# A change to a kernel

A Trainium2 kernel in raw Bass. Each change is traced through the code before it is run; then its result is given, and at the end why.

## The inputs

From the reference program:

~~~python
kernel_name = 'mk_conv_seq_d2_conv_nchw256_r4_4a30dc'
~~~

The reference program's inputs, by name, type and shape:

~~~text
x: float32 [8, 64, 32, 32]
L0_conv_ln1_scale: float32 [64]
L0_conv_ln1_bias: float32 [64]
L0_conv_w_qkv: float32 [64, 192]
L0_conv_b_qkv: float32 [192]
L0_conv_w_proj: float32 [64, 64]
L0_conv_b_proj: float32 [64]
L0_conv_rel_bias_table: float32 [225, 8]
L0_conv_ln2_scale: float32 [64]
L0_conv_ln2_bias: float32 [64]
L0_conv_w_mlp1: float32 [64, 256]
L0_conv_b_mlp1: float32 [256]
L0_conv_w_mlp2: float32 [256, 64]
L0_conv_b_mlp2: float32 [64]
L1_conv_pw1_w: float32 [64, 64]
L1_conv_pw1_b: float32 [64]
L1_conv_fc1_w: float32 [128, 64]
L1_conv_fc1_b: float32 [128]
L1_conv_fc2_w: float32 [64, 128]
L1_conv_fc2_b: float32 [64]
L1_conv_off_w: float32 [6, 64]
L1_conv_off_b: float32 [6]
L1_conv_dw3: float32 [64, 1, 3, 3]
L1_conv_dw5: float32 [64, 1, 5, 5]
L1_conv_dw7: float32 [64, 1, 7, 7]
L1_conv_pw_w: float32 [64, 192]
L1_conv_pw_b: float32 [64]
~~~

## The kernel

This version passes the check below. Parts that the changes do not touch are left out, as marked.

~~~python
import numpy as np
import concourse.bass as bass
from concourse import mybir
from contextlib import ExitStack
B, C, H, W = 8, 64, 32, 32
WS, NH, HD = 8, 8, 8
NB4 = B // 2
PIX = H * W
COLS = NB4 * PIX
G = 512
NG = COLS // G
NW = G // (WS * WS)
T = WS * WS
HIDDEN = 4 * C
KS = C // 2
KERNELS = (3, 5, 7)
TAP = 7
PAD = TAP // 2
PATCH = WS * (2 * WS - 1)
PW = W + 2 * PAD
PIMG = PW * (H + 2 * PAD)
SHIFTS = 128 // KS
NKT = (TAP + 1) // SHIFTS * TAP
SIMG = PW * (PIMG // PW - (SHIFTS - 1))
NTAP = NKT * 2
GATES = ((0, NB4 // 2), (NB4 // 2, NB4 // 2))
EPS1 = 1e-5
SCALE = float(HD) ** -0.5
# ... lines 29 to 41 left out
_CONST = {
# ... lines 43 to 56 left out
_AT, _n = {}, 0
for _k, _v in _CONST.items():
    _AT[_k] = (_n, _n + _v.shape[1])
    _n += _v.shape[1]
NCONST = _n
NFIRST = _AT["average"][1]
_WEIGHTS = {"vec": 16, "proj_w": 128, "mlp2_w": 2 * C, "pw1_w": 128, "fc1_w": 2 * C, "fc2_w": C, "off_w": 6,
            "off_bias": 6, "fc2_bias": C, "fuse_w": 3 * C, "taps": 3 * NTAP}
_RAW = {"qkv": 3 * 128, "proj": 128, "mlp1": 2 * HIDDEN}
def _columns(sizes):
    at, n = {}, 0
    for name, size in sizes.items():
        at[name] = (n, n + size)
        n += size
    return at, n
_WAT, NWEIGHT = _columns(_WEIGHTS)
_RAT, NRAW = _columns(_RAW)
def _constants():
    return np.ascontiguousarray(np.concatenate([np.asarray(v, np.float32) for v in _CONST.values()], axis=1))
def conv_seq_kernel(nc, d, out):
    F32, F32R = mybir.dt.float32, mybir.dt.float32r
    ALU, ACT, AX = mybir.AluOpType, mybir.ActivationFunctionType, mybir.AxisListType
    ctx = ExitStack()
    with ctx:
        attention_memory = ExitStack()
        def sb(name, shape, dt=F32, stack=ctx):
            return stack.enter_context(nc.sbuf_tensor(name, shape, dt))
        def sem(name):
            return ctx.enter_context(nc.semaphore(name))
        consts = sb("consts", [128, NCONST])
        def const(name):
            a, b = _AT[name]
            return consts[:, a:b]
        x = sb("x", [128, COLS])
        x1 = sb("x1", [128, COLS])
        x2 = x
        normed2 = sb("normed2", [128, COLS])
        weights = sb("weights", [128, NWEIGHT])
        def weight(name):
            a, b = _WAT[name]
            return weights[:, a:b]
        vec = weight("vec")
# ... lines 99 to 102 left out
        taps = weight("taps").rearrange("p (m t) -> p m t", t=NTAP)
        fc2_bias, off_bias = weight("fc2_bias")[0:B], weight("off_bias")
        qkv_w = sb("qkv_w", [128, 3, 128])
        mlp1_w = sb("mlp1_w", [128, 2, HIDDEN])
        qkv_bias = sb("qkv_bias", [128, 3])
        q_bias = sb("q_bias", [128, 1])
        proj_bias = sb("proj_bias", [128, 1])
# ... lines 110 to 113 left out
        square, logvar = square_logvar[:, 0, :], square_logvar[:, 1, :]
        square_logvar2 = sb("square_logvar2", [128, 2, G])
        square2, logvar2 = square_logvar2[:, 0, :], square_logvar2[:, 1, :]
# ... lines 117 to 123 left out
        def at(name, shape, dt=F32):
            return sb(name, shape, dt, attention_memory)
        q_heads = at("q_heads", [128, 2, NW, NH, T])
# ... lines 127 to 135 left out
        q, k, normed, rstd = (at(n, [128, G]) for n in ("q", "k", "normed", "rstd"))
        attended, projected, rstd2 = (at(n, [128, G]) for n in ("attended", "projected", "rstd2"))
        inv_sum = at("inv_sum", [128, 4 * T])
        raw = probs[:].rearrange("p w n -> p (w n)")[:, 0:NRAW]
        qkv_raw, proj_raw, mlp1_raw = (raw[:, a:b] for a, b in _RAT.values())
        qkv_raw = qkv_raw.rearrange("p (i o) -> p i o", i=3)
        mlp1_raw = mlp1_raw.rearrange("p (b f) -> p b f", b=2)
        attention_memory.close()
        images = sb("images", [128, 2, NB4, PIMG], F32R)
        shifted = sb("shifted", [128, 2, 2, SIMG], F32R)
        conv_w0 = sb("conv_w0", [128, 2, NKT, 128], F32R)
        before_v = 4 * NW * NH * T + 4 * NW * 128 + 3 * NH * T + 128
        small = sb("small", [128, before_v - 2 * NB4 * PIMG - 4 * SIMG - 2 * NKT * 128])
        hidden = sb("hidden", [128, 2, 4, G])
        conv_w1 = sb("conv_w1", [128, 2, NKT, 128], F32R)
        conv_w = (conv_w0, conv_w1)
        whole_w = sb("whole_w", [128, 2, NKT, 128])
        product5 = sb("product5", [128, 2, 5 * 2, C])
        product3 = sb("product3", [128, 2, 3 * 2, C])
        tap_w = small[:, 0:3 * B * NTAP].rearrange("p (m b t) -> p m b t", m=3, b=B)
        ones = small[:, 3 * B * NTAP:3 * B * NTAP + 128]
        def gate_memory(space, nb):
            n, a0, out = 2 * nb, 0, {}
            for name, shape in (("off_products", (n, 6)), ("greater", (n, C)), ("equal", (n, C)), ("diag", (n, C)),
                                ("score_rep", (SHIFTS, KS)), ("live", (3, n, NTAP)), ("score_row", (C,)), ("offset", (n, 6)),
                                ("gain", (n, 6)), ("shift", (n, 6)), ("pooled", (2, nb)), ("fc1_out", (n,)), ("score_col", (n,)), ("rank", (n,))):
                size = int(np.prod(shape))
                dims = " ".join("abc"[:len(shape)])
                out[name] = space[:, a0:a0 + size].rearrange(f"p ({dims}) -> p {dims}", **dict(zip("abc", shape)))
                a0 += size
            return out
        gates = (gate_memory(whole_w[:, 1].rearrange("p t o -> p (t o)"), GATES[0][1]), gate_memory(x1[:], GATES[1][1]))
        psum = ctx.enter_context(nc.psum_tensor("psum", [128, 8, 512], F32))
        NORM, MISC0, MISC1, MAX0, PROB0, PV = 0, 1, 2, 3, 5, 7
        S = {n: sem(n) for n in (
            "zeroed", "eps_set", "center_in", "consts_in", "x_first", "x_rest", "qkv_in", "raw_in", "weights_in", "rel_in",
            "pe_qkv_bias", "dv_qkv_bias", "qkv_ready", "pe_biases", "weights_ready", "dv_rel_high", "rel_ready",
            "pe_xc", "pe_var", "pe_q", "pe_k", "pe_v", "pe_max", "pe_maxt", "pe_scores", "pe_pv", "pe_proj", "pe_xc2", "pe_var2",
            "ac_sq", "ac_log", "ac_rstd", "ac_q", "ac_k", "ac_v", "ac_probs", "ac_proj", "ac_sq2", "ac_log2", "ac_rstd2",
            "dv_normed", "dv_qb", "dv_kh", "dv_kb", "po_qh", "dv_max", "dv_maxt", "dv_minus", "dv_inv", "dv_att", "dv_x1", "dv_normed2",
# ... lines 176 to 179 left out
        HIDDEN0, MLP, PW1, GATE, CONV0 = 3, 1, (7, 2), 0, 3
        def x_view(g, s):
            base = g * G + s * (G // 2)
            return x[:, bass.ds(base, G // 2)].rearrange("p (a w b) -> p w a b", a=WS, b=WS)
        def stripe(t, s):
            return t[:, s * (G // 2):(s + 1) * (G // 2)].rearrange("p (w a b) -> p w a b", a=WS, b=WS)
# ... lines 186 to 196 left out
            tap = tap.rearrange("p b (h x) -> p (b h) x", h=NKT // TAP)[:, :, 2 * o:2 * (TAP - o)]
            return tap.unsqueeze(3).to_broadcast(shape), fuse_w[:, m, :].unsqueeze(1).unsqueeze(1).to_broadcast(shape)
        GATE_STEPS, GATE_PE, GATE_ACT = 19, 3, 4
        block = ctx.enter_context(nc.Block())
        @block.sync
        def _(sp):
            def load_x(b4, columns, done):
                for bh in range(2):
                    sp.dma_start(x[bh * C:(bh + 1) * C, b4 * PIX + columns.start:b4 * PIX + columns.stop],
                                 d["x"][bh * NB4 + b4, :, columns]).then_inc(done, 16)
            load_x(0, slice(0, G), S["x_first"])
            sp.dma_start(consts[:, NFIRST:], d["consts"][:, NFIRST:]).then_inc(S["consts_in"], 16)
            side = 2 * WS - 1
            run = ((WS - 1) * side + WS) * NH
            for n, name in enumerate(("rel_flipped", "rel_table")):
                src = bass.AP(d[name].tensor, d[name].offset, [[side * NH, WS], [NH, WS], [1, run]])
                sp.dma_start(rel_raw[:, n, :, :].rearrange("p f h -> p (f h)")[:, 0:run], src).then_inc(S["rel_in"], 16)
            load_x(0, slice(G, PIX), S["x_rest"])
            for b4 in range(1, NB4):
                load_x(b4, slice(0, PIX), S["x_rest"])
            def copy_images(b4, bh):
                sp.wait_ge(S["po_images"], NB4 + 2 * b4 + 2)
                for r in range(SHIFTS):
                    src = images[bh * C:bh * C + KS, :, bass.ds(b4, 1), r * PW:r * PW + SIMG].rearrange("p l b f -> p (l b) f")
                    sp.dma_start(shifted[r * KS:(r + 1) * KS, bh, :, :].bitcast(F32), src.bitcast(F32)).then_inc(S[f"shift_in{bh}"], 16)
            def store(b4, bh):
                sp.wait_ge(S["dv_result"], 2 * b4 + bh + 1)
                sp.dma_start(out[bass.ds(bh * NB4 + b4, 1), :, :].rearrange("b c f -> (b c) f"),
                             x2[bh * C:(bh + 1) * C, bass.ds(b4 * PIX, PIX)]).then_inc(S["out_done"], 16)
            copy_images(0, 0)
            copy_images(0, 1)
            with sp.Fori(0, NB4 - 1) as i:
                for bh in range(2):
                    sp.wait_ge(S["pe_conv"], 2 * i + bh + 1)
                    copy_images(i + 1, bh)
                    store(i, bh)
            for bh in range(2):
                store(NB4 - 1, bh)
            sp.wait_ge(S["out_done"], 16 * B)
        @block.gpsimd
        def _(pool):
            pool.memset(q_blocks[:].bitcast(F32), 0.0).then_inc(S["zeroed"], 1)
            for t in (v_blocks[:], k_blocks[:], gaps[:]):
                pool.memset(t, 0.0).then_inc(S["zeroed"], 1)
            pool.memset(ones8[:], 1.0).then_inc(S["zeroed"], 1)
            def q_head(n, par):
                if not (isinstance(n, int) and n < 2):
                    pool.wait_ge(S["pe_scores"], NW * (n - 1))
                pool.wait_ge(S["ac_q"], n + 1)
                shape = [128, NW // 2, NH, T]
                for s in range(2):
                    r = slice(s * NW // 2, (s + 1) * NW // 2)
                    some = q[:].rearrange("p (w t) -> p w t", t=T)[:, r]
                    pool.tensor_tensor(q_heads[:, par, r], some.unsqueeze(2).to_broadcast(shape),
                                       const("head_of_channel").unsqueeze(1).unsqueeze(3).to_broadcast(shape),
                                       ALU.mult).then_inc(S["po_qh"], 1)
            pool.wait_ge(S["consts_in"], 16)
            q_head(0, 0)
            q_head(1, 1)
            with pool.Fori(0, NG // 2 - 1) as i:
                q_head(2 * i + 2, 0)
                q_head(2 * i + 3, 1)
            pool.wait_ge(S["pe_scores"], NW * NG)
            for b4 in range(NB4):
                for part in range(2):
                    ins = pool.memset(images[:, part, b4, :].bitcast(F32), 0.0)
                ins.then_inc(S["po_images"], 1)
            pool.wait_ge(S["pe_pv"], 2 * NG)
            pool.memset(ones, 1.0).then_inc(S["zeroed"], 1)
            def low_image(n, b4, half):
                pool.wait_ge(S["ac_relu"], n + 1)
                pool.tensor_tensor(image_rows(1, n, b4, half), relu_out[:, half, :].rearrange("p (y x) -> p y x", x=W),
                                   image_rows(0, n, b4, half).bitcast(F32), ALU.subtract).then_inc(S["po_images"], 1)
            def products(b4, bh):
                u = 2 * b4 + bh
                if u >= 2:
                    pool.wait_ge(S["low_weights"], u - 1)
                pool.tensor_tensor(taps_window(whole_w[:, bh], 2), *factors(b4, bh, 2), ALU.mult).then_inc(S["po_product"], 1)
                if u > 0:
                    pool.wait_ge(S["dv_whole"], u)
                pool.tensor_tensor(product3[:], *factors(b4, bh, 0), ALU.mult).then_inc(S["po_product"], 1)
# ... lines 278 to 283 left out
                    low_image(2 * b4 + half, b4, half)
            low_image(NG - 4, NB4 - 2, 0)
            pool.wait_ge(S["gate_dve"], GATE_STEPS)
            products(0, 0)
            low_image(NG - 3, NB4 - 2, 1)
            products(0, 1)
            low_image(NG - 2, NB4 - 1, 0)
# ... lines 291 to 300 left out
        NBLOCKS, NZERO = 3, 6
        @block.scalar
        def _(act):
            act.dma_start(consts[:, 0:NFIRST], d["consts"][:, 0:NFIRST]).then_inc(S["center_in"], 16)
            act.dma_start(vec, d["weights"][:, 0:_WAT["vec"][1]]).then_inc(S["qkv_in"], 16)
            nqkv = _RAT["qkv"][1]
            act.dma_start(raw[:, 0:nqkv], d["raw"][:, 0:nqkv]).then_inc(S["qkv_in"], 16)
            act.dma_start(raw[:, nqkv:], d["raw"][:, nqkv:]).then_inc(S["raw_in"], 16)
            act.dma_start(weights[:, _WAT["vec"][1]:], d["weights"][:, _WAT["vec"][1]:]).then_inc(S["weights_in"], 16)
            def square_of_centered(n):
                act.wait_ge(S["pe_xc"], n + 1)
                act.activation(square, psum[:, NORM, :], ACT.Square).then_inc(S["ac_sq"], 1)
            def inverse_deviation(n):
                act.wait_ge(S["pe_var"], n + 1)
                act.activation(logvar, psum[:, MISC0, :], ACT.Ln, bias=eps[:, 0:1]).then_inc(S["ac_log"], 1)
                act.wait_ge(S["ac_log"], n + 1)
                act.activation(rstd[:], logvar, ACT.Exp, scale=-0.5).then_inc(S["ac_rstd"], 1)
            def evacuate_qkv(n, par):
                act.wait_ge(S["pe_q"], n + 1)
                if not (isinstance(n, int) and n == 0):
                    act.wait_ge(S["po_qh"], 2 * n)
                act.activation(q[:], psum[:, MISC0, :], ACT.Identity, bias=q_bias[:, 0:1], scale=SCALE).then_inc(S["ac_q"], 1)
                act.wait_ge(S["pe_k"], n + 1)
                act.activation(k[:], psum[:, MISC1, :], ACT.Identity, bias=qkv_bias[:, 1:2]).then_inc(S["ac_k"], 1)
                act.wait_ge(S["pe_v"], n + 1)
                vb = v_blocks[:, par, :].rearrange("p (w two h e) -> p w two h e", two=2, h=NH, e=32)
                vp = psum[:, MAX0 + 1, :].rearrange("p (w b h e) -> p w b h e", b=2, h=NH, e=HD)
                for odd in range(2):
                    for bh in range(2):
                        act.copy(vb[bh * C:(bh + 1) * C, :, odd, :, bh * HD:(bh + 1) * HD],
                                 vp[odd * T:(odd + 1) * T, :, bh, :, :]).then_inc(S["ac_v"], 1)
            def exponentials(g, w):
                act.wait_ge(S["pe_scores"], NW * g + w + 1)
                act.activation(probs[:, w, :], psum[:, PROB0 + w % 2, :], ACT.Exp).then_inc(S["ac_probs"], 1)
            def evacuate_projection(c):
                act.wait_ge(S["pe_proj"], c + 1)
                act.activation(projected[:], psum[:, MISC1, :], ACT.Identity, bias=proj_bias[:, 0:1]).then_inc(S["ac_proj"], 1)
            def square_of_centered2(c):
                act.wait_ge(S["pe_xc2"], c + 1)
                act.activation(square2, psum[:, NORM, :], ACT.Square).then_inc(S["ac_sq2"], 1)
            def inverse_deviation2(c):
                act.wait_ge(S["pe_var2"], c + 1)
                act.activation(logvar2, psum[:, MISC1, :], ACT.Ln, bias=eps[:, 0:1]).then_inc(S["ac_log2"], 1)
                act.wait_ge(S["ac_log2"], c + 1)
                act.activation(rstd2[:], logvar2, ACT.Exp, scale=-0.5).then_inc(S["ac_rstd2"], 1)
            def step(g, nxt, prev, par):
                if nxt is not None:
                    square_of_centered(nxt)
                exponentials(g, 0)
                exponentials(g, 1)
                if nxt is not None:
                    inverse_deviation(nxt)
                exponentials(g, 2)
                if prev is not None:
                    evacuate_projection(prev)
                exponentials(g, 3)
                if nxt is not None:
                    evacuate_qkv(nxt, 1 - par)
                exponentials(g, 4)
                if prev is not None:
                    square_of_centered2(prev)
                exponentials(g, 5)
                if prev is not None:
                    inverse_deviation2(prev)
                exponentials(g, 6)
                exponentials(g, 7)
            act.add_instruction(mybir.InstLoadActFuncSet(name=nc.get_next_instruction_name(), engine=mybir.EngineType.Activation, act_func_set_id=6))
            square_of_centered(0)
            act.wait_ge(S["eps_set"], 1)
            inverse_deviation(0)
            act.wait_ge(S["qkv_ready"], 1)
            act.wait_ge(S["zeroed"], NBLOCKS)
            evacuate_qkv(0, 0)
            act.wait_ge(S["weights_ready"], 1)
            step(0, 1, None, 0)
            with act.Fori(0, NG // 2 - 1) as i:
                step(2 * i + 1, 2 * i + 2, 2 * i, 1)
                step(2 * i + 2, 2 * i + 3, 2 * i + 1, 0)
            step(NG - 1, None, NG - 2, 1)
            def gelu(n, par, blocks=range(4)):
                for m in blocks:
                    act.wait_ge(S["pe_mlp1"], 4 * n + m + 1)
                    act.activation(hidden[:, par, m, :], psum[:, HIDDEN0 + m, :], ACT.Gelu,
                                   bias=mlp1_bias[:, m % 2:m % 2 + 1]).then_inc(S["ac_gelu"], 1)
# ... lines 385 to 404 left out
            def high_weights(u, bh):
                act.wait_ge(S["dv_whole"], u + 1)
                if not (isinstance(u, int) and u < 2):
                    act.wait_ge(S["pe_conv"], u - 1)
                act.copy(conv_w[bh][:, 0], whole_w[:, bh]).then_inc(S["ac_high"], 1)
            gelu(0, 0)
            evacuate_projection(NG - 1)
            act.wait_ge(S["pe_pv"], 2 * NG)
            gelu(1, 1, range(0, 2))
            square_of_centered2(NG - 1)
            gelu(1, 1, range(2, 4))
# ... lines 416 to 439 left out
                    high_weights(2 * b4 + bh, bh)
        @block.tensor
        def _(pe):
            def centered(n):
                for s in range(2):
                    ins = pe.matmul(psum[:, NORM, s * 256:(s + 1) * 256], const("center"), x_view(n, s), start=True, stop=True)
                ins.then_inc(S["pe_xc"], 1)
            def variance(n, first=False):
                pe.wait_ge(S["ac_sq"], n + 1)
                if not first:
                    pe.wait_ge(S["dv_maxt"], n)
                pe.matmul(psum[:, MISC0, :], const("average"), square, start=True, stop=True).then_inc(S["pe_var"], 1)
            def qkv(n, first=False, second=False):
                pe.wait_ge(S["dv_normed"], n + 1)
                pe.matmul(psum[:, MISC0, :], qkv_w[:, 0, :], normed[:], start=True, stop=True).then_inc(S["pe_q"], 1)
                if not (first or second):
                    pe.wait_ge(S["ac_proj"], n - 1)
                pe.matmul(psum[:, MISC1, :], qkv_w[:, 1, :], normed[:], start=True, stop=True).then_inc(S["pe_k"], 1)
                if not first:
                    pe.wait_ge(S["dv_max"], NW * n)
                for m in range(4):
                    ins = pe.matmul(psum[:, MAX0 + 1, m * 128:(m + 1) * 128], normed[:, m * 128:(m + 1) * 128],
                                    qkv_w[:, 2, :], start=True, stop=True)
                ins.then_inc(S["pe_v"], 1)
            def scores_for_max(n, w):
                if w == 0:
                    pe.wait_ge(S["dv_qb"], n + 1)
                    pe.wait_ge(S["dv_kh"], n + 1)
                if w == 1:
                    pe.wait_ge(S["ac_v"], 4 * (n + 1))
                if w >= 2:
                    pe.wait_ge(S["dv_max"], NW * n + w - 1)
                pe.matmul(psum[:, MAX0 + w % 2, :], q_blocks[:, w, :], k_heads[:, w, :, :], start=True, stop=False)
                pe.matmul(psum[:, MAX0 + w % 2, :], reverse[:], rel[:, 0, :], start=False, stop=True).then_inc(S["pe_max"], 1)
            def transpose_maxima(n):
                pe.wait_ge(S["dv_max"], NW * (n + 1))
                pe.wait_ge(S["ac_q"], n + 1)
                pe.matmul(psum[0:C, MISC0, 0:128], maxima[:], const("ident"), start=True, stop=True).then_inc(S["pe_maxt"], 1)
            def scores(g, w, par):
                if w == 0:
                    pe.wait_ge(S["dv_kb"], g + 1)
                    pe.wait_ge(S["po_qh"], 2 * g + 1)
                    pe.wait_ge(S["dv_minus"], g + 1)
                if not (isinstance(g, int) and NW * g + w < 2):
                    pe.wait_ge(S["ac_probs"], NW * g + w - 1)
                if w == NW // 2:
                    pe.wait_ge(S["po_qh"], 2 * g + 2)
                bank = psum[:, PROB0 + w % 2, :]
                pe.matmul(bank, k_blocks[:, par, w, :], q_heads[:, par, w, :, :], start=True, stop=False)
                pe.matmul(bank, reverse[:], rel[:, 1, :], start=False, stop=False)
                pe.matmul(bank, pick[:, w, :], minus_max[:, :, :], start=False, stop=True).then_inc(S["pe_scores"], 1)
# ... lines 491 to 508 left out
            def projection(c):
                pe.wait_ge(S["dv_att"], 2 * (c + 1))
                pe.matmul(psum[:, MISC1, :], proj_w, attended[:], start=True, stop=True).then_inc(S["pe_proj"], 1)
            def centered2(c):
                pe.wait_ge(S["dv_x1"], c + 1)
                pe.matmul(psum[:, NORM, :], const("center"), x1[:, bass.ds(c * G, G)], start=True, stop=True).then_inc(S["pe_xc2"], 1)
            def variance2(c):
                pe.wait_ge(S["ac_sq2"], c + 1)
                if not (isinstance(c, int) and c >= NG - 2):
                    pe.wait_ge(S["ac_k"], c + 3)
                else:
                    pe.wait_ge(S["ac_proj"], c + 1)
                pe.matmul(psum[:, MISC1, :], const("average"), square2, start=True, stop=True).then_inc(S["pe_var2"], 1)
            def step(g, nxt, prev, par):
                if nxt is not None:
                    centered(nxt)
                scores(g, 0, par)
                scores(g, 1, par)
                if nxt is not None:
                    variance(nxt)
                scores(g, 2, par)
                if prev is not None:
                    projection(prev)
                scores(g, 3, par)
                if nxt is not None:
                    qkv(nxt, second=isinstance(nxt, int) and nxt == 1)
                scores(g, 4, par)
                weighted_values(g, 0, par)
                if prev is not None:
                    centered2(prev)
                scores(g, 5, par)
                if prev is not None:
                    variance2(prev)
                if nxt is not None:
                    for w in range(2):
                        scores_for_max(nxt, w)
                scores(g, 6, par)
                if nxt is not None:
                    for w in range(2, 4):
                        scores_for_max(nxt, w)
                scores(g, 7, par)
                if nxt is not None:
                    for w in range(4, 8):
                        scores_for_max(nxt, w)
                weighted_values(g, 1, par)
                if nxt is not None:
                    transpose_maxima(nxt)
            pe.wait_ge(S["center_in"], 16)
            pe.wait_ge(S["x_first"], 32)
            centered(0)
            pe.wait_ge(S["qkv_in"], 32)
            for m in range(3):
                ins = pe.matmul(psum[:, PV, m:m + 1], qkv_raw[:, m, :], vec[:, 1:2], start=True, stop=True)
            ins.then_inc(S["pe_qkv_bias"], 1)
            variance(0, first=True)
            pe.wait_ge(S["qkv_ready"], 1)
            qkv(0, first=True)
            pe.wait_ge(S["raw_in"], 16)
            for f in range(2):
                pe.matmul(psum[:, PV, 3 + f:4 + f], mlp1_raw[:, 0, f * 128:(f + 1) * 128], vec[:, 3:4], start=True, stop=True)
            pe.matmul(psum[:, PV, 5:6], proj_raw, qkv_bias[:, 2:3], start=True, stop=True).then_inc(S["pe_biases"], 1)
            pe.wait_ge(S["rel_ready"], 1)
            for w in range(NW):
                scores_for_max(0, w)
            transpose_maxima(0)
            pe.wait_ge(S["weights_in"], 16)
            pe.wait_ge(S["weights_ready"], 1)
            pe.wait_ge(S["x_rest"], 32 * NB4)
            step(0, 1, None, 0)
# ... lines 578 to 581 left out
            def mlp1(n, blocks=range(4)):
                pe.wait_ge(S["dv_normed2"], n + 1)
                for m in blocks:
                    bh, f = m // 2, m % 2
                    if not (isinstance(n, int) and n == 0):
                        pe.wait_ge(S["ac_gelu"], 4 * n + m - 3)
                    pe.matmul(psum[:, HIDDEN0 + m, :], mlp1_w[:, bh, f * 128:(f + 1) * 128], normed2[:, bass.ds(n * G, G)],
                              start=True, stop=True).then_inc(S["pe_mlp1"], 1)
            def mlp2(n, par):
                if not (isinstance(n, int) and n == 0):
                    pe.wait_ge(S["ac_mlp"], n)
                for f in range(2):
                    for bh in range(2):
                        if f == 0:
                            pe.wait_ge(S["ac_gelu"], 4 * n + 2 * bh + 2)
                        ins = pe.matmul(psum[bh * C:(bh + 1) * C, MLP, :], mlp2_w[:, f, :], hidden[:, par, 2 * bh + f, :],
                                        start=f == 0, stop=f == 1)
                ins.then_inc(S["pe_mlp2"], 1)
# ... lines 600 to 669 left out
        @block.vector
        def _(dve):
            dve.memset(eps[:], EPS1).then_inc(S["eps_set"], 1)
            dve.wait_ge(S["qkv_in"], 32)
            dve.tensor_scalar(qkv_w[:], qkv_raw, vec[:, 0:1], None, ALU.mult)
            dve.wait_ge(S["pe_qkv_bias"], 1)
            dve.tensor_tensor(qkv_bias[:], psum[:, PV, 0:3], vec[:, 4:7], ALU.add).then_inc(S["dv_qkv_bias"], 1)
            dve.wait_ge(S["dv_qkv_bias"], 1)
            dve.tensor_scalar(q_bias[:], qkv_bias[:, 0:1], SCALE, None, ALU.mult).then_inc(S["qkv_ready"], 1)
            def other_weights():
                dve.wait_ge(S["raw_in"], 16)
                dve.tensor_scalar(mlp1_w[:], mlp1_raw, vec[:, 2:3], None, ALU.mult)
                dve.wait_ge(S["pe_biases"], 1)
                dve.tensor_tensor(mlp1_bias[:], psum[:, PV, 3:5], vec[:, 11:13], ALU.add)
                dve.tensor_tensor(proj_bias[:], psum[:, PV, 5:6], vec[:, 7:8], ALU.add).then_inc(S["weights_ready"], 1)
            def patches(n):
                return rel_raw[:, n, :, :].rearrange("p (a b) h -> p h a b", a=WS)[:, :, :, 0:WS]
            def split_bias():
                dve.wait_ge(S["rel_in"], 32)
                dve.wait_ge(S["consts_in"], 16)
                for n in range(2):
                    ins = dve.tensor_copy(rel[0:T, n, :].rearrange("p (h a b) -> p h a b", h=NH, a=WS), patches(n))
                ins.then_inc(S["dv_rel_high"], 1)
                dve.tensor_copy(reverse[:], const("reverse"))
                dve.tensor_tensor(pick[:], const("window_of_row").unsqueeze(2).to_broadcast([128, NW, 128]),
                                  const("same_half").unsqueeze(1).to_broadcast([128, NW, 128]), ALU.mult)
                dve.wait_ge(S["dv_rel_high"], 1)
                for n in range(2):
                    high = rel[0:T, n, :].bitcast(F32).rearrange("p (h a b) -> p h a b", h=NH, a=WS)
                    ins = dve.tensor_tensor(rel[T:128, n, :].rearrange("p (h a b) -> p h a b", h=NH, a=WS),
                                            patches(n), high, ALU.subtract)
                ins.then_inc(S["rel_ready"], 1)
            def normalise(n):
                dve.wait_ge(S["ac_rstd"], n + 1)
                dve.tensor_tensor(normed[:], psum[:, NORM, :], rstd[:], ALU.mult).then_inc(S["dv_normed"], 1)
            def q_block(n):
                dve.wait_ge(S["ac_q"], n + 1)
                for bh in range(2):
                    r = slice(bh * C, (bh + 1) * C)
                    ins = dve.tensor_copy(q_blocks[r, :, bh * T:(bh + 1) * T], q[r, :].rearrange("p (w t) -> p w t", t=T))
                ins.then_inc(S["dv_qb"], 1)
# ... lines 711 to 726 left out
            def spread_maxima(n):
                dve.wait_ge(S["pe_maxt"], n + 1)
                dve.tensor_scalar(maxima_t[0:C, :], psum[0:C, MISC0, 0:T], -1.0, None, ALU.mult)
                dve.tensor_scalar(maxima_t[C:128, :], psum[0:C, MISC0, T:2 * T], -1.0, None, ALU.mult).then_inc(S["dv_maxt"], 1)
                dve.wait_ge(S["dv_maxt"], n + 1)
                dve.tensor_tensor(minus_max[:], maxima_t[:].unsqueeze(1).to_broadcast([128, NH, T]),
                                  const("head_of_row").unsqueeze(2).to_broadcast([128, NH, T]), ALU.mult).then_inc(S["dv_minus"], 1)
            def divide_by_sums(g, quad):
                dve.wait_ge(S["pe_pv"], 2 * g + quad + 1)
                dve.reciprocal(inv_sum[:], psum[:, PV, 256:512]).then_inc(S["dv_inv"], 1)
                dve.wait_ge(S["dv_inv"], 2 * g + quad + 1)
                for j in range(4):
                    for p in range(4):
                        w = 4 * quad + p
                        ins = dve.tensor_tensor(attended[32 * j:32 * j + 32, w * T:(w + 1) * T],
                                                psum[32 * p:32 * p + 32, PV, j * T:(j + 1) * T],
                                                inv_sum[32 * p:32 * p + 32, j * T:(j + 1) * T], ALU.mult)
                ins.then_inc(S["dv_att"], 1)
            def add_residual(c):
                dve.wait_ge(S["ac_proj"], c + 1)
                for s in range(2):
                    o = x1[:, bass.ds(c * G + s * 256, 256)].rearrange("p (w a b) -> p w a b", a=WS, b=WS)
                    ins = dve.tensor_tensor(o, stripe(projected, s), x_view(c, s), ALU.add)
                ins.then_inc(S["dv_x1"], 1)
            def normalise2(c):
                dve.wait_ge(S["ac_rstd2"], c + 1)
                dve.tensor_tensor(normed2[:, bass.ds(c * G, G)], psum[:, NORM, :], rstd2[:], ALU.mult).then_inc(S["dv_normed2"], 1)
            def step(g, nxt, prev, par):
                if nxt is not None:
                    normalise(nxt)
                if prev is not None:
                    add_residual(prev)
                if nxt is not None:
                    q_block(nxt)
                    k_head(nxt)
                    k_block(nxt, 1 - par)
                divide_by_sums(g, 0)
                if nxt is not None:
                    take_maximum(nxt, 0)
                    take_maximum(nxt, 1)
                if prev is not None:
                    normalise2(prev)
                if nxt is not None:
                    for w in range(2, NW):
                        take_maximum(nxt, w)
                    spread_maxima(nxt)
                divide_by_sums(g, 1)
            split_bias()
            normalise(0)
            dve.wait_ge(S["zeroed"], NBLOCKS)
            q_block(0)
            k_head(0)
# ... lines 779 to 943 left out
def _pack(sizes, parts):
    at, n = _columns(sizes)
    packed = np.zeros((128, n), np.float32)
    for name, blocks in parts.items():
        for row, column, v in blocks:
            v = v.reshape(len(v), -1)
            packed[row:row + v.shape[0], at[name][0] + column:at[name][0] + column + v.shape[1]] = v
    return packed
def _layout(inputs):
# ... lines 953 to 960 left out
    w_qkv, w_proj, w_mlp1 = a[L0 + "w_qkv"].reshape(C, 3, C), a[L0 + "w_proj"], a[L0 + "w_mlp1"]
    halves = (0, C)
# ... lines 963 to 967 left out
    vec = [(r, 0, by_channel) for r in halves] + [(0, 11, a[L0 + "b_mlp1"].reshape(2, 128).T), (0, 13, a[L1 + "fc1_b"].reshape(128, 1))]
    table = a[L0 + "rel_bias_table"]
    return {
# ... lines 971 to 985 left out
        "raw": _pack(_RAW, {
            "qkv": [(r, i * 128 + r, w_qkv[:, i]) for r in halves for i in range(3)],
            "proj": [(r, r, w_proj) for r in halves],
            "mlp1": [(r, r // C * HIDDEN, w_mlp1) for r in halves],
        }),
        "rel_flipped": table[::-1], "rel_table": table,
    }
def kernel(**inputs):
# ... lines 994 to 997 left out
    for name, v in _layout(inputs).items():
        v = np.ascontiguousarray(v)
        arrays[f"in_{name}"] = v
        args[name] = nc.dram_tensor(f"in_{name}", v.shape, mybir.dt.from_np(v.dtype), kind="ExternalInput").ap()
    out = nc.dram_tensor("out", (B, C, PIX), mybir.dt.float32, kind="ExternalOutput").ap()
# ... lines 1003 to 1006 left out
~~~

## The check

Each version is built for the chip and then run in the instruction-level simulator with its race detector on. The run must end, and the outputs must be finite and agree with the reference within bounds. A version can fail by a data race, a semaphore race, a deadlock, NaN or inf, wrong values, a read of memory that it has not written, or a refusal by the build. The simulator fills memory that was never written with NaN and refuses most reads of bytes that still belong to an earlier tile.

## Change 1, to the kernel above

~~~diff
--- before.py
+++ after.py
@@ -59,10 +59,9 @@
     _AT[_k] = (_n, _n + _v.shape[1])
     _n += _v.shape[1]
 NCONST = _n
-NFIRST = _AT["average"][1]
 _WEIGHTS = {"vec": 16, "proj_w": 128, "mlp2_w": 2 * C, "pw1_w": 128, "fc1_w": 2 * C, "fc2_w": C, "off_w": 6,
             "off_bias": 6, "fc2_bias": C, "fuse_w": 3 * C, "taps": 3 * NTAP}
-_RAW = {"qkv": 3 * 128, "proj": 128, "mlp1": 2 * HIDDEN}
+_RAW = {"qkv": 3 * 128, "proj": 128, "mlp1": HIDDEN}
 def _columns(sizes):
     at, n = {}, 0
     for name, size in sizes.items():
@@ -71,6 +70,7 @@
     return at, n
 _WAT, NWEIGHT = _columns(_WEIGHTS)
 _RAT, NRAW = _columns(_RAW)
+NFIRST = _AT["average"][1]
 def _constants():
     return np.ascontiguousarray(np.concatenate([np.asarray(v, np.float32) for v in _CONST.values()], axis=1))
 def conv_seq_kernel(nc, d, out):
@@ -84,13 +84,13 @@
         def sem(name):
             return ctx.enter_context(nc.semaphore(name))
         consts = sb("consts", [128, NCONST])
+        center_average = sb("center_average", [128, 2, 128], F32R)
         def const(name):
             a, b = _AT[name]
             return consts[:, a:b]
         x = sb("x", [128, COLS])
         x1 = sb("x1", [128, COLS])
         x2 = x
-        normed2 = sb("normed2", [128, COLS])
         weights = sb("weights", [128, NWEIGHT])
         def weight(name):
             a, b = _WAT[name]
@@ -103,7 +103,7 @@
         taps = weight("taps").rearrange("p (m t) -> p m t", t=NTAP)
         fc2_bias, off_bias = weight("fc2_bias")[0:B], weight("off_bias")
         qkv_w = sb("qkv_w", [128, 3, 128])
-        mlp1_w = sb("mlp1_w", [128, 2, HIDDEN])
+        mlp1_w = sb("mlp1_w", [128, 2, HIDDEN], F32R)
         qkv_bias = sb("qkv_bias", [128, 3])
         q_bias = sb("q_bias", [128, 1])
         proj_bias = sb("proj_bias", [128, 1])
@@ -136,10 +136,11 @@
         q, k, normed, rstd = (at(n, [128, G]) for n in ("q", "k", "normed", "rstd"))
         attended, projected, rstd2 = (at(n, [128, G]) for n in ("attended", "projected", "rstd2"))
         inv_sum = at("inv_sum", [128, 4 * T])
+        parts = at("parts", [128, 2, G], F32R)
+        normed2 = at("normed2", [128, 2, COLS], F32R)
         raw = probs[:].rearrange("p w n -> p (w n)")[:, 0:NRAW]
         qkv_raw, proj_raw, mlp1_raw = (raw[:, a:b] for a, b in _RAT.values())
         qkv_raw = qkv_raw.rearrange("p (i o) -> p i o", i=3)
-        mlp1_raw = mlp1_raw.rearrange("p (b f) -> p b f", b=2)
         attention_memory.close()
         images = sb("images", [128, 2, NB4, PIMG], F32R)
         shifted = sb("shifted", [128, 2, 2, SIMG], F32R)
@@ -147,6 +148,7 @@
         before_v = 4 * NW * NH * T + 4 * NW * 128 + 3 * NH * T + 128
         small = sb("small", [128, before_v - 2 * NB4 * PIMG - 4 * SIMG - 2 * NKT * 128])
         hidden = sb("hidden", [128, 2, 4, G])
+        gate0_memory = sb("gate0_memory", [128, 1600])
         conv_w1 = sb("conv_w1", [128, 2, NKT, 128], F32R)
         conv_w = (conv_w0, conv_w1)
         whole_w = sb("whole_w", [128, 2, NKT, 128])
@@ -164,12 +166,13 @@
                 out[name] = space[:, a0:a0 + size].rearrange(f"p ({dims}) -> p {dims}", **dict(zip("abc", shape)))
                 a0 += size
             return out
-        gates = (gate_memory(whole_w[:, 1].rearrange("p t o -> p (t o)"), GATES[0][1]), gate_memory(x1[:], GATES[1][1]))
+        gates = (gate_memory(gate0_memory[:], GATES[0][1]), gate_memory(x1[:], GATES[1][1]))
         psum = ctx.enter_context(nc.psum_tensor("psum", [128, 8, 512], F32))
         NORM, MISC0, MISC1, MAX0, PROB0, PV = 0, 1, 2, 3, 5, 7
         S = {n: sem(n) for n in (
             "zeroed", "eps_set", "center_in", "consts_in", "x_first", "x_rest", "qkv_in", "raw_in", "weights_in", "rel_in",
-            "pe_qkv_bias", "dv_qkv_bias", "qkv_ready", "pe_biases", "weights_ready", "dv_rel_high", "rel_ready",
+            "pe_qkv_bias", "dv_qkv_bias", "qkv_ready", "pe_biases", "weights_ready", "dv_rel_high", "rel_ready", "dv_center", "dv_scaled", "dv_high",
+            "ac_x", "ac_x1", "x_low", "square_low", "x1_low", "square2_low", "dv_whole2", "dv_high2",
             "pe_xc", "pe_var", "pe_q", "pe_k", "pe_v", "pe_max", "pe_maxt", "pe_scores", "pe_pv", "pe_proj", "pe_xc2", "pe_var2",
             "ac_sq", "ac_log", "ac_rstd", "ac_q", "ac_k", "ac_v", "ac_probs", "ac_proj", "ac_sq2", "ac_log2", "ac_rstd2",
             "dv_normed", "dv_qb", "dv_kh", "dv_kb", "po_qh", "dv_max", "dv_maxt", "dv_minus", "dv_inv", "dv_att", "dv_x1", "dv_normed2",
@@ -197,6 +200,14 @@
             tap = tap.rearrange("p b (h x) -> p (b h) x", h=NKT // TAP)[:, :, 2 * o:2 * (TAP - o)]
             return tap.unsqueeze(3).to_broadcast(shape), fuse_w[:, m, :].unsqueeze(1).unsqueeze(1).to_broadcast(shape)
         GATE_STEPS, GATE_PE, GATE_ACT = 19, 3, 4
+        def low_part(engine, whole, high, low):
+            return engine.tensor_tensor(low, whole, high.bitcast(F32), ALU.subtract)
+        def low_of_x(engine, n):
+            for s in range(2):
+                ins = low_part(engine, x_view(n, s), stripe(parts[:, 0, :], s), stripe(parts[:, 1, :], s))
+            ins.then_inc(S["x_low"], 1)
+        def low_of_square(engine):
+            low_part(engine, square, parts[:, 0, :], parts[:, 1, :]).then_inc(S["square_low"], 1)
         block = ctx.enter_context(nc.Block())
         @block.sync
         def _(sp):
@@ -239,23 +250,46 @@
             for t in (v_blocks[:], k_blocks[:], gaps[:]):
                 pool.memset(t, 0.0).then_inc(S["zeroed"], 1)
             pool.memset(ones8[:], 1.0).then_inc(S["zeroed"], 1)
-            def q_head(n, par):
+            def q_head(n, par, s):
                 if not (isinstance(n, int) and n < 2):
                     pool.wait_ge(S["pe_scores"], NW * (n - 1))
                 pool.wait_ge(S["ac_q"], n + 1)
                 shape = [128, NW // 2, NH, T]
-                for s in range(2):
-                    r = slice(s * NW // 2, (s + 1) * NW // 2)
-                    some = q[:].rearrange("p (w t) -> p w t", t=T)[:, r]
-                    pool.tensor_tensor(q_heads[:, par, r], some.unsqueeze(2).to_broadcast(shape),
-                                       const("head_of_channel").unsqueeze(1).unsqueeze(3).to_broadcast(shape),
-                                       ALU.mult).then_inc(S["po_qh"], 1)
+                r = slice(s * NW // 2, (s + 1) * NW // 2)
+                some = q[:].rearrange("p (w t) -> p w t", t=T)[:, r]
+                pool.tensor_tensor(q_heads[:, par, r], some.unsqueeze(2).to_broadcast(shape),
+                                   const("head_of_channel").unsqueeze(1).unsqueeze(3).to_broadcast(shape),
+                                   ALU.mult).then_inc(S["po_qh"], 1)
+            def low_of_x1(c):
+                pool.wait_ge(S["ac_x1"], c + 1)
+                low_part(pool, x1[:, bass.ds(c * G, G)], parts[:, 0, :], parts[:, 1, :]).then_inc(S["x1_low"], 1)
+            def low_of_square2(c):
+                pool.wait_ge(S["ac_sq2"], c + 1)
+                low_part(pool, square2, parts[:, 0, :], parts[:, 1, :]).then_inc(S["square2_low"], 1)
+            def step(nxt, prev, par):
+                if nxt is not None:
+                    pool.wait_ge(S["ac_x"], nxt + 1)
+                    low_of_x(pool, nxt)
+                    pool.wait_ge(S["ac_sq"], nxt + 1)
+                    low_of_square(pool)
+                if prev is not None:
+                    low_of_x1(prev)
+                if nxt is not None:
+                    q_head(nxt, 1 - par, 0)
+                if prev is not None:
+                    low_of_square2(prev)
+                if nxt is not None:
+                    q_head(nxt, 1 - par, 1)
             pool.wait_ge(S["consts_in"], 16)
-            q_head(0, 0)
-            q_head(1, 1)
+            q_head(0, 0, 0)
+            q_head(0, 0, 1)
+            step(1, None, 0)
             with pool.Fori(0, NG // 2 - 1) as i:
-                q_head(2 * i + 2, 0)
-                q_head(2 * i + 3, 1)
+                step(2 * i + 2, 2 * i, 1)
+                step(2 * i + 3, 2 * i + 1, 0)
+            step(None, NG - 2, 1)
+            low_of_x1(NG - 1)
+            low_of_square2(NG - 1)
             pool.wait_ge(S["pe_scores"], NW * NG)
             for b4 in range(NB4):
                 for part in range(2):
@@ -284,6 +318,7 @@
                     low_image(2 * b4 + half, b4, half)
             low_image(NG - 4, NB4 - 2, 0)
             pool.wait_ge(S["gate_dve"], GATE_STEPS)
+            pool.wait_ge(S["pe_mlp1"], 4 * NG)
             products(0, 0)
             low_image(NG - 3, NB4 - 2, 1)
             products(0, 1)
@@ -307,8 +342,13 @@
             act.dma_start(raw[:, 0:nqkv], d["raw"][:, 0:nqkv]).then_inc(S["qkv_in"], 16)
             act.dma_start(raw[:, nqkv:], d["raw"][:, nqkv:]).then_inc(S["raw_in"], 16)
             act.dma_start(weights[:, _WAT["vec"][1]:], d["weights"][:, _WAT["vec"][1]:]).then_inc(S["weights_in"], 16)
+            def high_of_x(n):
+                for s in range(2):
+                    ins = act.copy(stripe(parts[:, 0, :], s), x_view(n, s))
+                ins.then_inc(S["ac_x"], 1)
             def square_of_centered(n):
                 act.wait_ge(S["pe_xc"], n + 1)
+                act.activation(parts[:, 0, :], psum[:, NORM, :], ACT.Square)
                 act.activation(square, psum[:, NORM, :], ACT.Square).then_inc(S["ac_sq"], 1)
             def inverse_deviation(n):
                 act.wait_ge(S["pe_var"], n + 1)
@@ -335,8 +375,12 @@
             def evacuate_projection(c):
                 act.wait_ge(S["pe_proj"], c + 1)
                 act.activation(projected[:], psum[:, MISC1, :], ACT.Identity, bias=proj_bias[:, 0:1]).then_inc(S["ac_proj"], 1)
+            def high_of_x1(c):
+                act.wait_ge(S["dv_x1"], c + 1)
+                act.copy(parts[:, 0, :], x1[:, bass.ds(c * G, G)]).then_inc(S["ac_x1"], 1)
             def square_of_centered2(c):
                 act.wait_ge(S["pe_xc2"], c + 1)
+                act.activation(parts[:, 0, :], psum[:, NORM, :], ACT.Square)
                 act.activation(square2, psum[:, NORM, :], ACT.Square).then_inc(S["ac_sq2"], 1)
             def inverse_deviation2(c):
                 act.wait_ge(S["pe_var2"], c + 1)
@@ -345,6 +389,7 @@
                 act.activation(rstd2[:], logvar2, ACT.Exp, scale=-0.5).then_inc(S["ac_rstd2"], 1)
             def step(g, nxt, prev, par):
                 if nxt is not None:
+                    high_of_x(nxt)
                     square_of_centered(nxt)
                 exponentials(g, 0)
                 exponentials(g, 1)
@@ -354,6 +399,8 @@
                 if prev is not None:
                     evacuate_projection(prev)
                 exponentials(g, 3)
+                if prev is not None:
+                    high_of_x1(prev)
                 if nxt is not None:
                     evacuate_qkv(nxt, 1 - par)
                 exponentials(g, 4)
@@ -365,12 +412,15 @@
                 exponentials(g, 6)
                 exponentials(g, 7)
             act.add_instruction(mybir.InstLoadActFuncSet(name=nc.get_next_instruction_name(), engine=mybir.EngineType.Activation, act_func_set_id=6))
+            act.wait_ge(S["x_first"], 32)
+            high_of_x(0)
             square_of_centered(0)
             act.wait_ge(S["eps_set"], 1)
             inverse_deviation(0)
             act.wait_ge(S["qkv_ready"], 1)
             act.wait_ge(S["zeroed"], NBLOCKS)
             evacuate_qkv(0, 0)
+            act.wait_ge(S["x_rest"], 32 * NB4)
             act.wait_ge(S["weights_ready"], 1)
             step(0, 1, None, 0)
             with act.Fori(0, NG // 2 - 1) as i:
@@ -409,6 +459,7 @@
                 act.copy(conv_w[bh][:, 0], whole_w[:, bh]).then_inc(S["ac_high"], 1)
             gelu(0, 0)
             evacuate_projection(NG - 1)
+            high_of_x1(NG - 1)
             act.wait_ge(S["pe_pv"], 2 * NG)
             gelu(1, 1, range(0, 2))
             square_of_centered2(NG - 1)
@@ -440,15 +491,18 @@
                     high_weights(2 * b4 + bh, bh)
         @block.tensor
         def _(pe):
+            def over_channels(bank, which):
+                for part in range(2):
+                    ins = pe.matmul(psum[:, bank, :], center_average[:, which, :], parts[:, part, :], start=part == 0, stop=part == 1)
+                return ins
             def centered(n):
-                for s in range(2):
-                    ins = pe.matmul(psum[:, NORM, s * 256:(s + 1) * 256], const("center"), x_view(n, s), start=True, stop=True)
-                ins.then_inc(S["pe_xc"], 1)
+                pe.wait_ge(S["x_low"], n + 1)
+                over_channels(NORM, 0).then_inc(S["pe_xc"], 1)
             def variance(n, first=False):
-                pe.wait_ge(S["ac_sq"], n + 1)
+                pe.wait_ge(S["square_low"], n + 1)
                 if not first:
                     pe.wait_ge(S["dv_maxt"], n)
-                pe.matmul(psum[:, MISC0, :], const("average"), square, start=True, stop=True).then_inc(S["pe_var"], 1)
+                over_channels(MISC0, 1).then_inc(S["pe_var"], 1)
             def qkv(n, first=False, second=False):
                 pe.wait_ge(S["dv_normed"], n + 1)
                 pe.matmul(psum[:, MISC0, :], qkv_w[:, 0, :], normed[:], start=True, stop=True).then_inc(S["pe_q"], 1)
@@ -510,15 +564,15 @@
                 pe.wait_ge(S["dv_att"], 2 * (c + 1))
                 pe.matmul(psum[:, MISC1, :], proj_w, attended[:], start=True, stop=True).then_inc(S["pe_proj"], 1)
             def centered2(c):
-                pe.wait_ge(S["dv_x1"], c + 1)
-                pe.matmul(psum[:, NORM, :], const("center"), x1[:, bass.ds(c * G, G)], start=True, stop=True).then_inc(S["pe_xc2"], 1)
+                pe.wait_ge(S["x1_low"], c + 1)
+                over_channels(NORM, 0).then_inc(S["pe_xc2"], 1)
             def variance2(c):
-                pe.wait_ge(S["ac_sq2"], c + 1)
+                pe.wait_ge(S["square2_low"], c + 1)
                 if not (isinstance(c, int) and c >= NG - 2):
                     pe.wait_ge(S["ac_k"], c + 3)
                 else:
                     pe.wait_ge(S["ac_proj"], c + 1)
-                pe.matmul(psum[:, MISC1, :], const("average"), square2, start=True, stop=True).then_inc(S["pe_var2"], 1)
+                over_channels(MISC1, 1).then_inc(S["pe_var2"], 1)
             def step(g, nxt, prev, par):
                 if nxt is not None:
                     centered(nxt)
@@ -537,11 +591,11 @@
                 if prev is not None:
                     centered2(prev)
                 scores(g, 5, par)
+                if nxt is not None:
+                    for w in range(2):
+                        scores_for_max(nxt, w)
                 if prev is not None:
                     variance2(prev)
-                if nxt is not None:
-                    for w in range(2):
-                        scores_for_max(nxt, w)
                 scores(g, 6, par)
                 if nxt is not None:
                     for w in range(2, 4):
@@ -553,8 +607,7 @@
                 weighted_values(g, 1, par)
                 if nxt is not None:
                     transpose_maxima(nxt)
-            pe.wait_ge(S["center_in"], 16)
-            pe.wait_ge(S["x_first"], 32)
+            pe.wait_ge(S["dv_center"], 1)
             centered(0)
             pe.wait_ge(S["qkv_in"], 32)
             for m in range(3):
@@ -565,7 +618,7 @@
             qkv(0, first=True)
             pe.wait_ge(S["raw_in"], 16)
             for f in range(2):
-                pe.matmul(psum[:, PV, 3 + f:4 + f], mlp1_raw[:, 0, f * 128:(f + 1) * 128], vec[:, 3:4], start=True, stop=True)
+                pe.matmul(psum[:, PV, 3 + f:4 + f], mlp1_raw[0:C, f * 128:(f + 1) * 128], vec[0:C, 3:4], start=True, stop=True)
             pe.matmul(psum[:, PV, 5:6], proj_raw, qkv_bias[:, 2:3], start=True, stop=True).then_inc(S["pe_biases"], 1)
             pe.wait_ge(S["rel_ready"], 1)
             for w in range(NW):
@@ -585,8 +638,10 @@
                     bh, f = m // 2, m % 2
                     if not (isinstance(n, int) and n == 0):
                         pe.wait_ge(S["ac_gelu"], 4 * n + m - 3)
-                    pe.matmul(psum[:, HIDDEN0 + m, :], mlp1_w[:, bh, f * 128:(f + 1) * 128], normed2[:, bass.ds(n * G, G)],
-                              start=True, stop=True).then_inc(S["pe_mlp1"], 1)
+                    for part in range(2):
+                        ins = pe.matmul(psum[:, HIDDEN0 + m, :], mlp1_w[:, part, f * 128:(f + 1) * 128],
+                                        normed2[:, bh, bass.ds(n * G, G)], start=part == 0, stop=part == 1)
+                    ins.then_inc(S["pe_mlp1"], 1)
             def mlp2(n, par):
                 if not (isinstance(n, int) and n == 0):
                     pe.wait_ge(S["ac_mlp"], n)
@@ -670,6 +725,10 @@
         @block.vector
         def _(dve):
             dve.memset(eps[:], EPS1).then_inc(S["eps_set"], 1)
+            dve.wait_ge(S["center_in"], 16)
+            dve.tensor_copy(center_average[:].rearrange("p m c -> p (m c)"), consts[:, 0:NFIRST]).then_inc(S["dv_center"], 1)
+            dve.wait_ge(S["ac_x"], 1)
+            low_of_x(dve, 0)
             dve.wait_ge(S["qkv_in"], 32)
             dve.tensor_scalar(qkv_w[:], qkv_raw, vec[:, 0:1], None, ALU.mult)
             dve.wait_ge(S["pe_qkv_bias"], 1)
@@ -678,8 +737,12 @@
             dve.tensor_scalar(q_bias[:], qkv_bias[:, 0:1], SCALE, None, ALU.mult).then_inc(S["qkv_ready"], 1)
             def other_weights():
                 dve.wait_ge(S["raw_in"], 16)
-                dve.tensor_scalar(mlp1_w[:], mlp1_raw, vec[:, 2:3], None, ALU.mult)
                 dve.wait_ge(S["pe_biases"], 1)
+                dve.tensor_scalar(mlp1_raw, mlp1_raw, vec[:, 2:3], None, ALU.mult).then_inc(S["dv_scaled"], 1)
+                dve.wait_ge(S["dv_scaled"], 1)
+                dve.tensor_copy(mlp1_w[:, 0, :], mlp1_raw).then_inc(S["dv_high"], 1)
+                dve.wait_ge(S["dv_high"], 1)
+                low_part(dve, mlp1_raw, mlp1_w[:, 0, :], mlp1_w[:, 1, :])
                 dve.tensor_tensor(mlp1_bias[:], psum[:, PV, 3:5], vec[:, 11:13], ALU.add)
                 dve.tensor_tensor(proj_bias[:], psum[:, PV, 5:6], vec[:, 7:8], ALU.add).then_inc(S["weights_ready"], 1)
             def patches(n):
@@ -750,7 +813,17 @@
                 ins.then_inc(S["dv_x1"], 1)
             def normalise2(c):
                 dve.wait_ge(S["ac_rstd2"], c + 1)
-                dve.tensor_tensor(normed2[:, bass.ds(c * G, G)], psum[:, NORM, :], rstd2[:], ALU.mult).then_inc(S["dv_normed2"], 1)
+                dve.tensor_tensor(rstd2[:], psum[:, NORM, :], rstd2[:], ALU.mult).then_inc(S["dv_whole2"], 1)
+                dve.wait_ge(S["dv_whole2"], c + 1)
+                for bh in range(2):
+                    r = slice(bh * C, (bh + 1) * C)
+                    ins = dve.tensor_copy(normed2[r, bh, bass.ds(c * G, G)], rstd2[r, :])
+                ins.then_inc(S["dv_high2"], 1)
+                dve.wait_ge(S["dv_high2"], c + 1)
+                for bh in range(2):
+                    r, other = slice(bh * C, (bh + 1) * C), slice((1 - bh) * C, (2 - bh) * C)
+                    ins = low_part(dve, rstd2[r, :], normed2[r, bh, bass.ds(c * G, G)], normed2[other, bh, bass.ds(c * G, G)])
+                ins.then_inc(S["dv_normed2"], 1)
             def step(g, nxt, prev, par):
                 if nxt is not None:
                     normalise(nxt)
@@ -772,6 +845,8 @@
                     spread_maxima(nxt)
                 divide_by_sums(g, 1)
             split_bias()
+            dve.wait_ge(S["ac_sq"], 1)
+            low_of_square(dve)
             normalise(0)
             dve.wait_ge(S["zeroed"], NBLOCKS)
             q_block(0)
@@ -986,7 +1061,7 @@
         "raw": _pack(_RAW, {
             "qkv": [(r, i * 128 + r, w_qkv[:, i]) for r in halves for i in range(3)],
             "proj": [(r, r, w_proj) for r in halves],
-            "mlp1": [(r, r // C * HIDDEN, w_mlp1) for r in halves],
+            "mlp1": [(r, 0, w_mlp1) for r in halves],
         }),
         "rel_flipped": table[::-1], "rel_table": table,
     }
~~~

### Trace

1. Hunks in order.
- Constants: `NFIRST` moves; `_RAW["mlp1"]` goes from 512 to 256 columns.
- SBUF: new `center_average`, `parts` and `gate0_memory`. `normed2` becomes `[128, 2, COLS]` F32R inside the attention stack; `mlp1_w` becomes F32R.
- Semaphores: `dv_center`, `dv_scaled`, `dv_high`, `ac_x`, `ac_x1`, `x_low`, `square_low`, `x1_low`, `square2_low`, `dv_whole2`, `dv_high2`.
- GpSimd: `q_head` is split per half, new low-part steps, and a `pe_mlp1` wait before `products`.
- ScalarE: high parts, squares written twice, waits on `x_first` and `x_rest`.
- TensorE: `over_channels` into NORM, MISC0 and MISC1; `variance2` now follows two `scores_for_max`; `mlp1` accumulates two parts.
- VectorE: constant copy, low parts of group 0, mlp1 weight split, `normalise2` split.
- Host: both mlp1 halves start at column 0.

2. `center_average`: `consts[:, 0:NFIRST]` is copied after `center_in` and must be 256 wide for the copy. The moved `NFIRST` expression is identical. `_CONST` is mostly unprinted, but the DMA of `0:NFIRST` under `center_in` served both matrices before. TensorE waits `dv_center` 1, so the source is written before any read.

3. Can `parts[:, 0]` be overwritten while TensorE still reads it? Group 0: ScalarE writes x, VectorE writes part 1, `x_low` = 1, TensorE reads, `pe_xc` = 1. Only then does `square_of_centered` overwrite part 0. VectorE's `low_of_square` gives `square_low` = 1, `variance` reads, and `inverse_deviation(0)` waits `pe_var` 1 before `high_of_x(1)`.
Middle trip, step(3, 4, 2): `high_of_x(4)` follows `inverse_deviation2(1)`, which waited `pe_var2` 2. `high_of_x1(2)` follows `inverse_deviation(4)`, which waited `pe_var` 5.
Last: `high_of_x1(7)` follows `inverse_deviation2(6)`, which waited `pe_var2` 7. Every rewrite sits behind the matmul that read the old data.

4. `x_low` and `square_low` have two incrementers, VectorE for n = 0 and GpSimd afterwards. Could GpSimd satisfy TensorE's first wait? GpSimd's first needs `ac_x` 2, issued after ScalarE saw `pe_xc` 1, itself after TensorE passed `x_low` 1. For `square_low`, `ac_sq` 2 follows `pe_var` 1. No rival increment can reach either first wait.

5. Removed waits. TensorE lost `center_in` and `x_first`; `dv_center` and the chain ScalarE `x_first` → `ac_x` → `x_low` carry them. For n ≥ 1, ScalarE waits `x_rest` 128 before `step(0, 1, None, 0)`, and GpSimd reads x only after `ac_x`. `centered2` lost `dv_x1`, but `x1_low` follows `ac_x1`, which follows `dv_x1`.

6. Deadlock in the attention loop, g = 3: GpSimd runs low x(4), low square(4), low x1(2), q_head(4, half 0), low square2(2), q_head(4, half 1). ScalarE runs high x(4), square(4), exps 0 and 1, deviation, exp 2, projection, exp 3, high x1(2), q/k/v(4), exp 4, square2(2). TensorE's `centered2(2)` needs x1_low 3, available after exp 3. `evacuate_qkv(4)` wants `po_qh` 8, from the previous trip. q_head(4, 0) wants `ac_q` 5 and scores 24, both earlier.
`variance2(2)` wants `square2_low` 3 and `ac_k` 5. `scores_for_max` 0 and 1 precede it, matching VectorE's two `take_maximum` calls before `normalise2`. The order is acyclic. The first trip (prev None) and the last (nxt None) drop entries, and in the last `variance2` waits `ac_proj` 7 in place of `ac_k`.

7. PSUM: NORM is read by `normalise2(prev)`. The next `centered` follows `transpose_maxima`, which waits `dv_max` counts issued after `normalise2` in VectorE's order. In MISC1, `variance2` waits `ac_k`, and later scores wait exponentials issued after `logvar2` was read. No two engines meet in either bank.

8. `normalise2`: `rstd2` is rewritten in place, then read for both parts. ScalarE's next write of `rstd2` needs `pe_var2` c+2, behind `dv_x1` c+2, which VectorE increments after `normalise2(c)`. Each image half fills its own 64 partitions with the high part and the other 64 with the low. All 128 rows of `normed2[:, bh]` are therefore written. The two inputs of `low_part` start in one quadrant, as the Trainium skill advises for VectorE.

9. mlp1 weights: the host puts w on both halves; scaling runs in place after `pe_biases`, so TensorE's raw read is over. The sum is (w_high + w_low)(n_high + n_low), equal to the old block-diagonal product. The bias matmul uses `[0:C]` in both operands, once per hidden column. `raw` lies in `probs`, first overwritten after `weights_ready`, which follows the low part. Fp32r with both parts retains the precision; center entries built from 1/64 are short binaries.

10. `gate0_memory`: for nb = 2, n = 4, NTAP = 28: 24 + 768 + 128 + 336 + 64 + 72 + 4 + 12 = 1408, within 1600.

11. Overlays. Behind `before_v` (22144 floats), `hidden` takes 4096, matching `v_blocks` if it comes next. Counting from there, with X floats of unprinted tensors, `normed2` covers X+4864 to X+13056. The new layout puts gate0 at 0–1600, conv_w1 to 5184, whole_w to 8768, product5 to 10048, product3 to 10816. So live `normed2` is aliased by whole_w and both products.
GpSimd's first product waits `pe_mlp1` 32, all eight groups. conv_w1 writes in `high_weights` wait `dv_whole`, after the products. The writer of `product5` is not printed; if it is `whole_weights` on VectorE ahead of its `po_product` wait, this could race. No printed line settles it.

12. Could that GpSimd wait deadlock? `mlp1(7)` needs `ac_gelu` for group 6, `dv_normed2` 8 and hidden TensorE predecessors. GpSimd has finished low_image(4) by then, so nothing printed needs a product first; the loop bodies are left out.

13. Space: the old peak, products included, had 12288 + 35456 floats of large tensors. The new one has 8192 + 256 + 39296 + X, the same 47744 plus X. X and the total cannot be formed from printed lines, so tightness remains a risk.

14. Weighing: handshakes, values and semaphores close. The riskiest new access is the products overwriting `normed2`, closed for GpSimd by `pool.wait_ge(S["pe_mlp1"], 4 * NG)`. Residual risks are the unseen `product5` writer and the SBUF total. The forecast is a pass.

Verdict before the run: it passes the check (chance of passing: 66 in 100).

### Result

The version passed the check.

## Why change 1 passed

A near version deadlocked:

~~~text
DeadlockException: Deadlock detected!
simulate(): machine quiescent with 38 timeline(s) still parked — deadlock:
  core 0 I-194: parked on SemWait { wait: SyncWait { sync_type: semaphore, id: 143, ant_name: Some("ac_q"), wait_mode: sem_ge_imm, wait_value: Some(1), wait_reg: None }, receive_overhead_ns: 35 }
  core 0 I-2084: parked on SemWait { wait: SyncWait { sync_type: semaphore, id: 110, ant_name: Some("pe_qkv_bias"), wait_mode: sem_ge_imm, wait_value: Some(1), wait_reg: None }, receive_overhead_ns: 7 }
[cut]
~~~

From that version to this one:

~~~diff
--- before.py
+++ after.py
@@ -728,4 +728,6 @@
             dve.wait_ge(S["center_in"], 16)
             dve.tensor_copy(center_average[:].rearrange("p m c -> p (m c)"), consts[:, 0:NFIRST]).then_inc(S["dv_center"], 1)
+            dve.wait_ge(S["ac_x"], 1)
+            low_of_x(dve, 0)
             dve.wait_ge(S["qkv_in"], 32)
             dve.tensor_scalar(qkv_w[:], qkv_raw, vec[:, 0:1], None, ALU.mult)
@@ -843,6 +845,4 @@
                     spread_maxima(nxt)
                 divide_by_sums(g, 1)
-            dve.wait_ge(S["ac_x"], 1)
-            low_of_x(dve, 0)
             split_bias()
             dve.wait_ge(S["ac_sq"], 1)
~~~

The change could most easily have broken at the start of group 0. TensorE now begins with `centered(0)`, which waits `x_low` 1, before the matmuls that raise `pe_qkv_bias`. VectorE must therefore raise `x_low` before its own wait on `pe_qkv_bias`. In the passing version `dve.wait_ge(S["ac_x"], 1)` and `low_of_x(dve, 0)` stand ahead of `dve.wait_ge(S["pe_qkv_bias"], 1)`. The ScalarE side needs only `x_first`, so the chain ends.

In the near version the same two lines stand just before `split_bias()`, behind that wait. VectorE waits for `pe_qkv_bias`, TensorE waits for `x_low` in front of the matmuls that raise it, and neither moves. The message shows I-2084 parked on `pe_qkv_bias` at 1, the likely VectorE wait, and I-194 on `ac_q` at 1, likely GpSimd's `q_head(0, 0, 0)` downstream. The TensorE entry is in the cut part.

The rule comes from the code: each engine takes its stream in order, so a producer must not stand behind a wait that its consumer satisfies only after its own wait for that product.

The low part of the square can stay later, since `variance(0, first=True)` follows the bias matmuls in TensorE's order.

On a chip. No chip run of this version is shown, and a pass in the simulator leaves that open.

The trace in hindsight. The forecast was right, but no step tested the place where the near version hung. Step 3 lists group 0's chain and step 5 the carriers of the removed waits; neither sets `x_low` against `pe_qkv_bias`. Step 6 checks only the loop for deadlock.

Step 10 holds on a recount: SHIFTS is 4, NKT is 14 and NTAP is 28, so `live` is 3·4·28 = 336, and the sum 24 + 768 + 128 + 336 + 64 + 72 + 4 + 12 = 1408 stands.

The pass settles the doubt on space (step 13) and, in the simulator, those on `product5` (step 11) and left-out loops (step 12), all resting on unprinted lines.

To carry over. When a change makes an engine's first matmul wait on a product of another engine, run both streams from their first instruction and check that the producer does not stand behind a wait which that matmul's successors satisfy.
